# A change to a kernel

A Trainium2 kernel in Tile for eight cores. Each change is traced through the code before it is run; then its result is given, and at the end why.

## The reference

~~~python
import numpy as np
import jax
import jax.numpy as jnp
def _softmax(x, axis=-1):
    return jax.nn.softmax(x, axis=axis)
def _gelu(x):
    return jax.nn.gelu(x, approximate=True)
def _silu(x):
    return jax.nn.silu(x)
def _sigmoid(x):
    return jax.nn.sigmoid(x)
def _layernorm(x, axis=-1, eps=1e-05):
    m = jnp.mean(x, axis=axis, keepdims=True)
    v = jnp.var(x, axis=axis, keepdims=True)
    return (x - m) / jnp.sqrt(v + eps)
def _scatter_add(tgt, idx, src, axis=0):
    return tgt.at[idx].add(src)
def _segment_sum(src, seg, n):
    return jax.ops.segment_sum(src, seg, n)
kernel_name = 'mk_prb_d1_jaxref_r4_309c20'
def setup_float32(seed: int=0):
    np.random.seed(seed)
    _w = jnp.asarray
    def _L0_attn_setup():
        import jax, jax.numpy as jnp
        import numpy as np
        B, T, C = (8, 256, 512)
        def wkv(time_decay, time_first, k, v):
            w = -jnp.exp(time_decay)
            u = time_first
            b, t, c = k.shape
            k_t = jnp.transpose(k, (1, 0, 2))
            v_t = jnp.transpose(v, (1, 0, 2))
            def step(carry, kv):
                p, q, o = carry
                kt, vt = kv
                no = jnp.maximum(o, u + kt)
                A = jnp.exp(o - no)
                Bc = jnp.exp(u + kt - no)
                y = (A * p + Bc * vt) / (A * q + Bc)
                no2 = jnp.maximum(w + o, kt)
                A2 = jnp.exp(w + o - no2)
                B2 = jnp.exp(kt - no2)
                return ((A2 * p + B2 * vt, A2 * q + B2, no2), y)
            init = (jnp.zeros((b, c), k.dtype), jnp.zeros((b, c), k.dtype), jnp.full((b, c), -1e+38, k.dtype))
            _, y = jax.lax.scan(step, init, (k_t, v_t))
            return jnp.transpose(y, (1, 0, 2))
        key = jax.random.key(0)
        k1, k2, k3, k4, k5 = jax.random.split(key, 5)
        x = jax.random.normal(k1, (B, T, C), dtype=jnp.float32)
        W_rvk = jax.random.normal(k2, (3 * C, C), dtype=jnp.float32) / np.sqrt(C).astype(np.float32)
        W_out = jax.random.normal(k3, (C, C), dtype=jnp.float32) / np.sqrt(C).astype(np.float32)
        time_decay = jax.random.normal(k4, (C,), dtype=jnp.float32) * 0.1
        time_first = jax.random.normal(k5, (C,), dtype=jnp.float32) * 0.1
        return {'x': x, 'W_rvk': W_rvk, 'W_out': W_out, 'time_decay': time_decay, 'time_first': time_first}
    _L0_attn_in = _L0_attn_setup()
    def _L0_ffn_setup():
        import jax, jax.numpy as jnp
        import numpy as np
        B, S, H = (2, 512, 512)
        INTER = 256
        N_ROUTED = 8
        ZERO = 4
        TOTAL = N_ROUTED + ZERO
        TOP_K = 2
        SCALE = 1.5
        key = jax.random.key(0)
        k0, k1, k2, k3, k4, k5 = jax.random.split(key, 6)
        w = 0.02
        return {'hidden_states': jax.random.normal(k0, (B, S, H), jnp.float32), 'classifier_w': jax.random.normal(k1, (TOTAL, H), jnp.float32) * w, 'e_score_correction_bias': jax.random.normal(k2, (TOTAL,), jnp.float32) * w, 'gate_w': jax.random.normal(k3, (N_ROUTED, INTER, H), jnp.float32) * w, 'up_w': jax.random.normal(k4, (N_ROUTED, INTER, H), jnp.float32) * w, 'down_w': jax.random.normal(k5, (N_ROUTED, H, INTER), jnp.float32) * w}
    _L0_ffn_in = _L0_ffn_setup()
    _d = {'L0_attn_x': _L0_attn_in['x'], 'L0_attn_W_rvk': _L0_attn_in['W_rvk'], 'L0_attn_W_out': _L0_attn_in['W_out'], 'L0_attn_time_decay': _L0_attn_in['time_decay'], 'L0_attn_time_first': _L0_attn_in['time_first'], 'L0_ffn_classifier_w': _L0_ffn_in['classifier_w'], 'L0_ffn_e_score_correction_bias': _L0_ffn_in['e_score_correction_bias'], 'L0_ffn_gate_w': _L0_ffn_in['gate_w'], 'L0_ffn_up_w': _L0_ffn_in['up_w'], 'L0_ffn_down_w': _L0_ffn_in['down_w']}
    _x0 = _d['L0_attn_x']
    _d['L0_attn_x'] = jax.random.normal(jax.random.fold_in(jax.random.key(0), 1), (1, 2048, 512), dtype=_x0.dtype)
    del _x0
    return _d
def reference_float32(L0_attn_x, L0_attn_W_rvk, L0_attn_W_out, L0_attn_time_decay, L0_attn_time_first, L0_ffn_classifier_w, L0_ffn_e_score_correction_bias, L0_ffn_gate_w, L0_ffn_up_w, L0_ffn_down_w):
    def _L0_attn_ref(x, W_rvk, W_out, time_decay, time_first):
        import jax, jax.numpy as jnp
        import numpy as np
        B, T, C = (8, 256, 512)
        def wkv(time_decay, time_first, k, v):
            w = -jnp.exp(time_decay)
            u = time_first
            b, t, c = k.shape
            k_t = jnp.transpose(k, (1, 0, 2))
            v_t = jnp.transpose(v, (1, 0, 2))
            def step(carry, kv):
                p, q, o = carry
                kt, vt = kv
                no = jnp.maximum(o, u + kt)
                A = jnp.exp(o - no)
                Bc = jnp.exp(u + kt - no)
                y = (A * p + Bc * vt) / (A * q + Bc)
                no2 = jnp.maximum(w + o, kt)
                A2 = jnp.exp(w + o - no2)
                B2 = jnp.exp(kt - no2)
                return ((A2 * p + B2 * vt, A2 * q + B2, no2), y)
            init = (jnp.zeros((b, c), k.dtype), jnp.zeros((b, c), k.dtype), jnp.full((b, c), -1e+38, k.dtype))
            _, y = jax.lax.scan(step, init, (k_t, v_t))
            return jnp.transpose(y, (1, 0, 2))
        rvk = jnp.einsum('btc,dc->btd', x, W_rvk)
        r, v, k = jnp.split(rvk, 3, axis=-1)
        y = jax.nn.sigmoid(r) * wkv(time_decay, time_first, k, v)
        return jnp.einsum('btc,dc->btd', y, W_out)
    def _L0_ffn_ref(hidden_states, classifier_w, e_score_correction_bias, gate_w, up_w, down_w):
        import jax, jax.numpy as jnp
        import numpy as np
        B, S, H = (2, 512, 512)
        INTER = 256
        N_ROUTED = 8
        ZERO = 4
        TOTAL = N_ROUTED + ZERO
        TOP_K = 2
        SCALE = 1.5
        x = hidden_states
        total = classifier_w.shape[0]
        n_routed = gate_w.shape[0]
        logits = jnp.einsum('bsh,eh->bse', x, classifier_w)
        probs = jax.nn.softmax(logits, axis=-1)
        biased = probs + e_score_correction_bias
        _, idx = jax.lax.top_k(biased, TOP_K)
        rw = jnp.take_along_axis(probs, idx, axis=-1) * SCALE
        w_full = jnp.sum(jax.nn.one_hot(idx, total, dtype=x.dtype) * rw[..., None], axis=-2)
        g = jnp.einsum('bsh,eih->bsei', x, gate_w)
        u = jnp.einsum('bsh,eih->bsei', x, up_w)
        act = jax.nn.silu(g) * u
        expert_out = jnp.einsum('bsei,ehi->bseh', act, down_w)
        out = jnp.einsum('bse,bseh->bsh', w_full[..., :n_routed], expert_out)
        out = out + x * jnp.sum(w_full[..., n_routed:], axis=-1, keepdims=True)
        return out
    x = L0_attn_x
    xn = _layernorm(x, axis=-1)
    x = x + _L0_attn_ref(xn, L0_attn_W_rvk, L0_attn_W_out, L0_attn_time_decay, L0_attn_time_first) + _L0_ffn_ref(xn, L0_ffn_classifier_w, L0_ffn_e_score_correction_bias, L0_ffn_gate_w, L0_ffn_up_w, L0_ffn_down_w)
    return x
def setup_inputs():
    return {k: jnp.asarray(v).astype(jnp.bfloat16) for k, v in setup_float32(0).items()}
def reference(**inputs):
    out = reference_float32(**{k: v.astype(jnp.float32) for k, v in inputs.items()})
    return jax.tree.map(lambda v: v.astype(jnp.bfloat16), out)
~~~

## The kernel

This version passes the check below.

~~~python
from concourse import mybir
import concourse.bass as bass
from concourse.kernels.custom_comms.operand import get_peer_info
from concourse.libnrt import PhysicalAddress
from concourse.masks import make_identity
from concourse.replica_groups import logical_to_physical_core_id
AX = ("core_a", "core_b", "hbm")
ACT = mybir.ActivationFunctionType
ALU = mybir.AluOpType
ENG = mybir.EngineType
X = mybir.AxisListType.X
BF = mybir.dt.bfloat16
F32 = mybir.dt.float32
NEG = -1e38
T = 256
NE = 8
def input_shard_spec():
    return {"L0_attn_x": (None, AX, None)}
def kernel(tc, ins, outs):
    nc = tc.nc
    with (
        tc.sbuf_pool(name="c", bufs=1) as cp,
        tc.sbuf_pool(name="wk", bufs=3) as wk,
        tc.psum_pool(name="po", bufs=1) as po,
        tc.psum_pool(name="pg", bufs=2) as pg,
        tc.psum_pool(name="pm", bufs=2) as pm,
    ):
        with tc.manual_schedule(engines={ENG.PE, ENG.Activation, ENG.DVE, ENG.Pool}):
            body(tc, nc, ins, outs, cp, wk, po, pg, pm)
def body(tc, nc, ins, outs, cp, wk, po, pg, pm):
    V, S, G, PE = nc.vector, nc.scalar, nc.gpsimd, nc.tensor
    out = outs[0]
    x = ins["L0_attn_x"]
    w_rvk, w_out = ins["L0_attn_W_rvk"], ins["L0_attn_W_out"]
    gw, uw, dw = ins["L0_ffn_gate_w"], ins["L0_ffn_up_w"], ins["L0_ffn_down_w"]
    cw, eb = ins["L0_ffn_classifier_w"], ins["L0_ffn_e_score_correction_bias"]
    td, tf = ins["L0_attn_time_decay"], ins["L0_attn_time_first"]
    xr = x[0].rearrange("(a p) d -> p a d", p=128)
    xs = [cp.tile([128, 512], BF, name=f"xs{a}") for a in range(2)]
    small = cp.tile([12, 512], BF, name="small")
    tdr = cp.tile([4, 128], BF, name="tdr")
    tfr = cp.tile([4, 128], BF, name="tfr")
    ebb = cp.tile([128, 12], BF, name="ebb")
    nc.sync.dma_start(out=xs[0][:], in_=xr[:, 0, :])
    nc.sync.dma_start(out=xs[1][:], in_=xr[:, 1, :])
    G.dma_start(out=tdr[:], in_=td[:].rearrange("(a p) -> a p", p=128))
    S.preload_act_table(ACT.Exp)
    wvk = cp.tile([128, 4, 1024], BF, name="wvk")
    wr = cp.tile([128, 4, 512], BF, name="wr")
    wpr = [(wr, 0), (wvk, 0), (wvk, 512)]
    wo = cp.tile([128, 4, 512], BF, name="wo")
    nc.sync.dma_start_transpose(wvk[:], w_rvk[512:1536, :])
    nc.sync.dma_start_transpose(wr[:], w_rvk[0:512, :])
    gt = [cp.tile([128, 4, 512], BF, name=f"gt{e}") for e in range(NE // 2)]
    ut = [cp.tile([128, 4, 512], BF, name=f"ut{e}") for e in range(NE // 2)]
    d01 = cp.tile([128, 2, 2048], BF, name="d01")
    d23 = [cp.tile([128, 2, 1024], BF, name=f"d{e}") for e in (2, 3)]
    def load_g(e):
        nc.sync.dma_start_transpose(gt[e][:], gw[2 * e : 2 * e + 2].rearrange("e i h -> (e i) h"))
    def load_u(e):
        nc.sync.dma_start_transpose(ut[e][:], uw[2 * e : 2 * e + 2].rearrange("e i h -> (e i) h"))
    def load_d(t, e0, e1):
        nc.sync.dma_start_transpose(t[:], dw[e0:e1].rearrange("e h i -> (e h) i"))
    def dcols(e, j, c0, c1):
        t, e0 = (d01, 0) if e < 4 else (d23[e // 2 - 2], e // 2 * 2)
        return t[:, j, (e - e0) * 512 + c0 : (e - e0) * 512 + c1]
    load_g(0)
    load_u(0)
    gn = cp.tile([128, 4, 512], BF, name="gn")
    nc.sync.dma_start(out=gn[:], in_=gw[2:4].rearrange("e (a p) h -> p (e a) h", p=128))
    ident = cp.tile([128, 128], BF, name="ident")
    junk = cp.tile([128, 512], BF, name="junk")
    V.memset(junk[:], 1.0)
    make_identity(nc, ident[:])
    mhalf = cp.tile([128, 2], F32, name="mhalf")
    G.memset(mhalf[:], -0.5)
    revt = cp.tile([128, T], F32, name="revt")
    G.iota(revt[:], pattern=[[-1, T]], base=T - 1, channel_multiplier=0, allow_small_or_imprecise_dtypes=True)
    fwdt = cp.tile([128, T], F32, name="fwdt")
    G.iota(fwdt[:], pattern=[[1, T]], base=1, channel_multiplier=0, allow_small_or_imprecise_dtypes=True)
    G.dma_start(out=tfr[:], in_=tf[:].rearrange("(a p) -> a p", p=128))
    G.dma_start(out=small[:], in_=cw[:, :])
    G.dma_start(out=ebb[:], in_=eb[:].unsqueeze(0).to_broadcast([128, 12]))
    iota12 = cp.tile([128, 12], F32, name="iota12")
    G.iota(iota12[:], pattern=[[1, 12]], base=0, channel_multiplier=0, allow_small_or_imprecise_dtypes=True)
    tab = cp.tile([128, 3, 16], F32, name="tab")
    mytab = cp.tile([128, 3, 8], F32, name="mytab")
    wd = cp.tile([128, 4, 8], F32, name="wd")
    nloc = cp.tile([128, 4, T + 1], F32, name="nloc")
    G.memset(nloc[:, :, 0], NEG)
    G.memset(tab[:], 0.0)
    G.iota(tab[:, 0, 0:7], pattern=[[-T, 7]], base=6 * T, channel_multiplier=0, allow_small_or_imprecise_dtypes=True)
    G.memset(tab[:, 1, 0:7], 1.0)
    G.memset(tab[:, 2, 7:16], NEG)
    def warm(n):
        for i in range(n):
            pj = pm.tile([128, 512], F32, name="pt")
            PE.matmul(pj[:], junk[:, 0:128], junk[:], start=True, stop=True)
    warm(4)
    st = cp.tile([128, 2, 6], F32, name="st")
    mv = [cp.tile([128, 2], F32, name=f"mv{a}") for a in range(2)]
    var = cp.tile([128, 2], F32, name="var")
    rstd = cp.tile([128, 2], F32, name="rstd")
    xn = [cp.tile([128, 512], BF, name=f"xn{a}") for a in range(2)]
    tdt = cp.tile([128, 4], F32, name="tdt")
    cwt = cp.tile([128, 4, 12], BF, name="cwt")
    pt = pm.tile([128, 4, 256], BF, name="pt")
    PE.transpose(pt[:, 0, 0:4], tdr[:], ident[0:4, 0:4])
    warm(7)
    wdec = cp.tile([128, 4], F32, name="wdec")
    nwdec = cp.tile([128, 4], F32, name="nwdec")
    hu = cp.tile([128, 4], F32, name="hu")
    dk = cp.tile([128, 4, T], F32, name="dk")
    dkf = cp.tile([128, 4, T], F32, name="dkf")
    S.activation(nwdec[:], pt[:, 0, 0:4], ACT.Exp)
    S.mul(wdec[:], nwdec[:], -1.0)
    for c in range(4):
        S.activation(dk[:, c, :], revt[:], ACT.Copy, scale=wdec[:, c : c + 1])
    for c in range(2):
        S.activation(dkf[:, c, :], fwdt[:], ACT.Copy, scale=wdec[:, c : c + 1])
    for a in range(2):
        V.bn_stats(out=st[:, a, :], in_=xs[a][:])
    for a in range(2):
        V.bn_aggr(out=mv[a][:], in_=st[:, a, :])
    for a in range(2):
        V.tensor_scalar_add(var[:, a : a + 1], mv[a][:, 1:2], 1e-5)
    G.tensor_tensor(out=rstd[:], in0=var[:], in1=mhalf[:], op=ALU.pow)
    for a in range(2):
        V.tensor_scalar(out=xn[a][:], in0=xs[a][:], scalar1=mv[a][:, 0:1], scalar2=rstd[:, a : a + 1], op0=ALU.subtract, op1=ALU.mult)
    pid = G.partition_id()
    G.tensor_copy(mytab[:], tab[:, :, bass.ds(7 - pid, 8)])
    xnt = cp.tile([128, 4, T], BF, name="xnt")
    pts = [pm.tile([128, 4, 256], BF, name="pt") for _ in range(2)]
    for a in range(2):
        for c in range(4):
            PE.transpose(pts[c // 2][:, c % 2, a * 128 : (a + 1) * 128], xn[a][:, c * 128 : (c + 1) * 128], ident[:])
    V.tensor_copy(xnt[:, 0:2, :], pts[0][:, 0:2, :])
    S.copy(xnt[:, 2:4, :], pts[1][:, 0:2, :])
    for c in range(2, 4):
        S.activation(dkf[:, c, :], fwdt[:], ACT.Copy, scale=wdec[:, c : c + 1])
    for c in range(4):
        V.scalar_tensor_tensor(out=wd[:, c, :], in0=mytab[:, 0, :], scalar=wdec[:, c : c + 1], in1=mytab[:, 2, :], op0=ALU.mult, op1=ALU.add)
    ksb = cp.tile([128, 4, T], F32, name="ksb")
    vsb = cp.tile([128, 4, T], BF, name="vsb")
    thr = cp.tile([128, 4, T], BF, name="thr")
    def proj(i, h):
        ps = pg.tile([128, 2, T], F32, name="gu"[h])
        for j in range(2):
            w, d0 = wpr[i]
            d0 += (2 * h + j) * 128
            for c in range(4):
                PE.matmul(ps[:, j, :], w[:, c, d0 : d0 + 128], xnt[:, c, :], start=(c == 0), stop=(c == 3))
        return ps
    summ = cp.tile([128, 3, 4], F32, name="summ")
    nego = cp.tile([128, 4], F32, name="nego")
    kd = cp.tile([128, 4, T], F32, name="kd")
    ke = cp.tile([128, 4, T], F32, name="ke")
    scr = cp.tile([128, T], F32, name="scr")
    mc = cp.tile([128, 4, T], F32, name="mc")
    mx = cp.tile([128, 2], F32, name="mx")
    pr = cp.tile([128, 2, 12], F32, name="pr")
    sm = cp.tile([128, 2], F32, name="sm")
    bi = cp.tile([128, 2, 12], F32, name="bi")
    m8 = cp.tile([128, 2, 8], F32, name="m8")
    i8 = cp.tile([128, 2, 8], mybir.dt.uint32, name="i8")
    i8f = cp.tile([128, 2, 8], F32, name="i8f")
    wt = cp.tile([128, 2, 12], F32, name="wt")
    wt2 = cp.tile([128, 2, 12], F32, name="wt2")
    wtb = cp.tile([128, 2, 8], BF, name="wtb")
    wz = cp.tile([128, 2], F32, name="wz")
    mloc = cp.tile([128, 4, T], F32, name="mloc")
    def nscan(c):
        V.tensor_tensor_scan(out=nloc[:, c, 1:], data0=ksb[:, c, :], data1=wdec[:, c : c + 1].to_broadcast([128, T]), initial=NEG, op0=ALU.max, op1=ALU.add)
    for h in range(2):
        hs = slice(2 * h, 2 * h + 2)
        ps = proj(2, h)
        S.copy(ksb[:, hs, :], ps[:])
        G.tensor_tensor(out=mc[:, hs, :], in0=dkf[:, hs, :], in1=ksb[:, hs, :], op=ALU.subtract)
        for c in (2 * h, 2 * h + 1):
            V.tensor_tensor_reduce(out=kd[:, c, :], in0=ksb[:, c, :], in1=dk[:, c, :], scale=1.0, scalar=NEG, op0=ALU.add, op1=ALU.max, accum_out=summ[:, 0, c : c + 1])
        V.tensor_scalar_mul(nego[:, hs], summ[:, 0, hs], -1.0)
    def chunk_q(c):
        S.activation(ke[:, c, :], kd[:, c, :], ACT.Exp, bias=nego[:, c : c + 1], accum_out=summ[:, 1, c : c + 1])
    def chunk_p(h, ps):
        S.copy(vsb[:, 2 * h : 2 * h + 2, :], ps[:])
        for c in (2 * h, 2 * h + 1):
            V.tensor_tensor_reduce(out=scr[:], in0=ke[:, c, :], in1=vsb[:, c, :], scale=1.0, scalar=0.0, op0=ALU.mult, op1=ALU.add, accum_out=summ[:, 2, c : c + 1])
    pt = pm.tile([128, 4, 256], BF, name="pt")
    for c in range(4):
        PE.transpose(pt[:, c, 0:12], small[0:12, c * 128 : (c + 1) * 128], ident[0:12, 0:12])
    PE.transpose(pt[:, 0, 16:20], tfr[:], ident[0:4, 0:4])
    V.tensor_copy(tdt[:], pt[:, 0, 16:20])
    V.tensor_copy(cwt[:], pt[:, :, 0:12])
    G.tensor_tensor(out=hu[:], in0=nwdec[:], in1=tdt[:], op=ALU.subtract)
    G.tensor_scalar_mul(hu[:], hu[:], 0.5)
    chunk_q(0)
    chunk_q(1)
    nscan(0)
    chunk_p(0, proj(1, 0))
    chunk_q(2)
    chunk_q(3)
    vps = proj(1, 1)
    lg = pm.tile([128, 4, 128], F32, name="pt")
    for a in range(2):
        for c in range(4):
            PE.matmul(lg[:, a, 0:12], xnt[:, c, a * 128 : (a + 1) * 128], cwt[:, c, :], start=(c == 0), stop=(c == 3))
    nscan(1)
    V.tensor_reduce(out=mx[:], in_=lg[:, 0:2, 0:12], axis=X, op=ALU.max, negate=True)
    chunk_p(1, vps)
    for a in range(2):
        S.activation(pr[:, a, :], lg[:, a, 0:12], ACT.Exp, bias=mx[:, a : a + 1], accum_out=sm[:, a : a + 1])
    allsum = cp.tile([128, 8, 12], F32, name="allsum")
    with tc.collective(replica_groups=[list(range(8))], shared_outs=[allsum[:]], sems=1) as cc:
        (recv,) = cc.sems
        cc.remote_dma_broadcast_einops(allsum[:], summ[:].rearrange("p a b -> p (a b)"), remote_sem=recv, repeat="R p f -> S p R f")
        cc.wait_inc(recv, 16, acquire=[allsum[:]])
    load_u(1)
    load_g(2)
    load_u(2)
    load_d(d01, 0, 4)
    load_g(3)
    load_u(3)
    load_d(d23[0], 4, 6)
    nc.sync.dma_start_transpose(wo[:], w_out[:, :])
    load_d(d23[1], 6, 8)
    for h in range(2):
        ps = proj(0, h)
        S.activation(thr[:, 2 * h : 2 * h + 2, :], ps[:], ACT.Tanh, scale=0.5)
    for c in range(2, 4):
        nscan(c)
    for h in range(2):
        hs = slice(2 * h, 2 * h + 2)
        G.tensor_tensor(out=mloc[:, hs, :], in0=nloc[:, hs, 0:T], in1=ksb[:, hs, :], op=ALU.subtract)
    def route_a():
        V.reciprocal(sm[:], sm[:])
        for a in range(2):
            V.tensor_scalar_mul(pr[:, a, :], pr[:, a, :], sm[:, a : a + 1])
        V.tensor_add(bi[:], pr[:], ebb[:].unsqueeze(1).to_broadcast([128, 2, 12]))
        for a in range(2):
            V.max(out=m8[:, a, :], in_=bi[:, a, :])
        V.tensor_scalar_mul(pr[:], pr[:], 1.5)
        for a in range(2):
            V.max_index(out=i8[:, a, :], in_max=m8[:, a, :], in_values=bi[:, a, :])
    def route_b():
        for a in range(2):
            V.scalar_tensor_tensor(out=wt[:, a, :], in0=iota12[:], scalar=i8f[:, a, 0:1], in1=pr[:, a, :], op0=ALU.is_equal, op1=ALU.mult)
            V.scalar_tensor_tensor(out=wt2[:, a, :], in0=iota12[:], scalar=i8f[:, a, 1:2], in1=pr[:, a, :], op0=ALU.is_equal, op1=ALU.mult)
        V.tensor_add(wt[:], wt[:], wt2[:])
    def route_c():
        V.tensor_copy(wtb[:], wt[:, :, 0:8])
        V.tensor_reduce(out=wz[:], in_=wt[:, :, 8:12], axis=X, op=ALU.add)
    res = [cp.tile([128, 512], F32, name=f"res{a}") for a in range(2)]
    def residual(a):
        G.tensor_scalar_mul(res[a][:], xn[a][:], wz[:, a : a + 1])
        G.tensor_tensor(out=res[a][:], in0=res[a][:], in1=xs[a][:], op=ALU.add)
    wbc = cp.tile([128, NE, T], BF, name="wbc")
    def bcast(e2):
        pb = pm.tile([128, 2, T], F32, name="pt")
        for j in range(2):
            for a in range(2):
                PE.matmul(pb[:, j, a * 128 : (a + 1) * 128], wtb[:, a, 2 * e2 + j : 2 * e2 + j + 1].to_broadcast([128, 128]), ident[:], start=True, stop=True)
        return e2, pb
    def bcast_out(e2, pb):
        S.copy(wbc[:, 2 * e2 : 2 * e2 + 2, :], pb[:])
    acc = [po.tile([128, 512], F32, name=f"acc{a}") for a in range(2)]
    def half_up(e, w, tag, t0, n):
        ps = pg.tile([128, 2, T], F32, name=tag)
        for j in range(2):
            i0 = (e % 2) * 256 + j * 128
            for c in range(4):
                PE.matmul(ps[:, j, 0:n], w[:, c, i0 : i0 + 128], xnt[:, c, t0 : t0 + n], start=(c == 0), stop=(c == 3))
        return ps
    def gate(e, t0=0, n=T):
        return half_up(e, gt[e // 2], "g", t0, n)
    def up(e, t0=0, n=T):
        return half_up(e, ut[e // 2], "u", t0, n)
    def gate_up(e, t0=0, n=T):
        return e, gate(e, t0, n), up(e, t0, n), t0, n
    def act_silu(e, pgt, put, t0, n, last=None):
        s = wk.tile([128, 2, T], BF, name="s")
        h = wk.tile([128, 2, T], BF, name="h")
        S.activation(s[:, :, 0:n], pgt[:, :, 0:n], ACT.Silu)
        V.tensor_mul(h[:, :, 0:n], put[:, :, 0:n], s[:, :, 0:n])
        return weigh(e, h, t0, n, last)
    def weigh(e, h, t0, n, last=None):
        ac = wk.tile([128, 2, T], BF, name="ac", bufs=9)
        (last or G).tensor_tensor(out=ac[:, :, 0:n], in0=h[:, :, 0:n], in1=wbc[:, e, t0 : t0 + n].unsqueeze(1).to_broadcast([128, 2, n]), op=ALU.mult)
        return e, ac, t0, n
    def tanh_act(e, pgt, put, t0, n):
        th = wk.tile([128, 2, T], BF, name="th")
        ub = wk.tile([128, 2, T], BF, name="ub")
        S.activation(th[:], pgt[:], ACT.Tanh, scale=0.5)
        S.activation(ub[:], put[:], ACT.Copy, scale=0.5)
        return e, pgt, th, ub
    def tanh_mul(e, pgt, th, ub):
        h = wk.tile([128, 2, T], BF, name="h")
        V.scalar_tensor_tensor(out=h[:], in0=th[:], scalar=1.0, in1=pgt[:], op0=ALU.add, op1=ALU.mult)
        V.tensor_mul(h[:], h[:], ub[:])
        return e, h, 0, T
    banks = [(acc[0], 0, 0, 512), (acc[1], 1, 0, 256)]
    def down(e, ac, t0, n, b, stop=False):
        start = e == 0
        ps, a, c0, c1 = banks[b]
        o = a * 128 - t0
        for j in range(2):
            PE.matmul(ps[:, 0 : c1 - c0], ac[:, j, o : o + 128], dcols(e, j, c0, c1), start=start and j == 0, stop=stop and j == 1)
    def down2(x):
        for b in range(len(banks)):
            down(*x, b)
    def wout(b):
        ps, a, c0, c1 = banks[b]
        for c in range(4):
            PE.matmul(ps[:, 0 : c1 - c0], yt[a][:, c, :], wo[:, c, c0:c1], start=False, stop=False)
    asv = allsum[:].rearrange("p r (a c) -> p a c r", a=3)
    oc = cp.tile([128, 4, 8], F32, name="oc")
    O = cp.tile([128, 4], F32, name="O")
    ec = cp.tile([128, 4, 8], F32, name="ec")
    qc = cp.tile([128, 4, 8], F32, name="qc")
    qc2 = cp.tile([128, 4, 8], F32, name="qc2")
    P0 = cp.tile([128, 4], F32, name="P0")
    Q0 = cp.tile([128, 4], F32, name="Q0")
    pfull = cp.tile([128, 4, T + 1], BF, name="pfull")
    qfull = cp.tile([128, 4, T + 1], BF, name="qfull")
    m = cp.tile([128, 4, T], F32, name="m")
    a2 = cp.tile([128, 4, T], BF, name="a2")
    b2 = cp.tile([128, 4, T], BF, name="b2")
    bv = cp.tile([128, 4, T], BF, name="bv")
    sg = cp.tile([128, 4, T], BF, name="sg")
    t1 = cp.tile([128, 4, T], BF, name="t1")
    t2 = cp.tile([128, 4, T], F32, name="t2")
    rec = cp.tile([128, 4, T], F32, name="rec")
    t3 = cp.tile([128, 4, T], BF, name="t3")
    r1 = cp.tile([128, 4, T], F32, name="r1")
    r2 = cp.tile([128, 4, T], F32, name="r2")
    yt = [cp.tile([128, 4, 128], BF, name=f"yt{a}") for a in range(2)]
    def decays_m(h):
        for c in (2 * h, 2 * h + 1):
            V.scalar_tensor_tensor(out=m[:, c, :], in0=mc[:, c, :], scalar=O[:, c : c + 1], in1=mloc[:, c, :], op0=ALU.add, op1=ALU.max)
    def decays(h):
        hs = slice(2 * h, 2 * h + 2)
        S.activation(r1[:, hs, :], m[:, hs, :], ACT.Relu)
        S.activation(b2[:, hs, :], r1[:, hs, :], ACT.Exp, scale=-1.0)
        S.activation(r2[:, hs, :], m[:, hs, :], ACT.Relu, scale=-1.0)
        S.activation(a2[:, hs, :], r2[:, hs, :], ACT.Exp, scale=-1.0)
        G.tensor_tensor(out=bv[:, hs, :], in0=b2[:, hs, :], in1=vsb[:, hs, :], op=ALU.mult)
    def bonus(c):
        S.activation(sg[:, c, :], m[:, c, :], ACT.Tanh, bias=hu[:, c : c + 1], scale=0.5)
    def scan_q(c):
        V.tensor_tensor_scan(out=qfull[:, c, 1:], data0=a2[:, c, :], data1=b2[:, c, :], initial=Q0[:, c : c + 1], op0=ALU.mult, op1=ALU.add)
    def scan_p(c):
        V.tensor_tensor_scan(out=pfull[:, c, 1:], data0=a2[:, c, :], data1=bv[:, c, :], initial=P0[:, c : c + 1], op0=ALU.mult, op1=ALU.add)
        G.tensor_tensor(out=t1[:, c, :], in0=pfull[:, c, 0:T], in1=vsb[:, c, :], op=ALU.subtract)
    def mix_den():
        V.tensor_scalar(out=sg[:], in0=sg[:], scalar1=0.5, scalar2=0.5, op0=ALU.mult, op1=ALU.add)
        V.scalar_tensor_tensor(out=t2[:], in0=qfull[:, :, 0:T], scalar=-1.0, in1=sg[:], op0=ALU.add, op1=ALU.mult)
        S.activation(t2[:], t2[:], ACT.Copy, bias=1.0)
    def mix(a):
        ts = slice(a * 128, a * 128 + 128)
        V.tensor_mul(t1[:, :, ts], t1[:, :, ts], sg[:, :, ts])
        V.tensor_add(t1[:, :, ts], t1[:, :, ts], vsb[:, :, ts])
        V.tensor_mul(t3[:, :, ts], t1[:, :, ts], thr[:, :, ts])
        V.tensor_mul(yt[a][:], t3[:, :, ts], rec[:, :, ts])
    g0 = gate_up(0)
    pw = [pm.tile([128, 2, 512], BF, name="pt") for _ in range(2)]
    for c in range(4):
        for a in range(4):
            PE.transpose(pw[c // 2][:, c % 2, a * 128 : (a + 1) * 128], gn[:, a, c * 128 : (c + 1) * 128], ident[:])
    g1 = gate_up(1)
    x0 = tanh_act(*g0)
    for h in range(2):
        S.copy(gt[1][:, 2 * h : 2 * h + 2, :], pw[h][:])
    route_a()
    V.tensor_add(oc[:], asv[:, 0], wd[:])
    V.tensor_copy(i8f[:], i8[:])
    V.tensor_reduce(out=O[:], in_=oc[:], axis=X, op=ALU.max)
    V.tensor_sub(oc[:], oc[:], O[:].unsqueeze(2).to_broadcast([128, 4, 8]))
    decays_m(0)
    S.activation(r1[:, 0:2, :], m[:, 0:2, :], ACT.Relu)
    S.activation(b2[:, 0:2, :], r1[:, 0:2, :], ACT.Exp, scale=-1.0)
    G.tensor_tensor(out=bv[:, 0:2, :], in0=b2[:, 0:2, :], in1=vsb[:, 0:2, :], op=ALU.mult)
    S.activation(ec[:], oc[:], ACT.Exp)
    G.tensor_tensor(out=ec[:], in0=ec[:], in1=mytab[:, 1, :].unsqueeze(1).to_broadcast([128, 4, 8]), op=ALU.mult)
    G.tensor_tensor(out=qc[:], in0=ec[:], in1=asv[:, 1], op=ALU.mult)
    G.tensor_tensor(out=qc2[:], in0=ec[:], in1=asv[:, 2], op=ALU.mult)
    G.tensor_scalar(out=thr[:], in0=thr[:], scalar1=0.5, scalar2=0.5, op0=ALU.mult, op1=ALU.add)
    x1 = tanh_act(*g1)
    S.activation(r2[:, 0:2, :], m[:, 0:2, :], ACT.Relu, scale=-1.0)
    S.activation(a2[:, 0:2, :], r2[:, 0:2, :], ACT.Exp, scale=-1.0)
    h0 = tanh_mul(*x0)
    route_b()
    route_c()
    h1 = tanh_mul(*x1)
    decays_m(1)
    V.tensor_reduce(out=Q0[:], in_=qc[:], axis=X, op=ALU.add)
    V.tensor_reduce(out=P0[:], in_=qc2[:], axis=X, op=ALU.add)
    g2 = gate_up(2)
    b0 = bcast(0)
    b1 = bcast(1)
    bcast_out(*b0)
    G.tensor_copy(qfull[:, :, 0], Q0[:])
    G.tensor_copy(pfull[:, :, 0], P0[:])
    a0 = weigh(*h0)
    bcast_out(*b1)
    a1 = weigh(*h1)
    x2 = tanh_act(*g2)
    decays(1)
    scan_q(0)
    scan_q(1)
    h2 = tanh_mul(*x2)
    a2_ = weigh(*h2)
    g3 = gate_up(3)
    scan_p(0)
    scan_p(1)
    x3 = tanh_act(*g3)
    for c in range(4):
        bonus(c)
    scan_q(2)
    scan_q(3)
    h3 = tanh_mul(*x3)
    a3_ = weigh(*h3)
    S.preload_act_table(ACT.Silu)
    mix_den()
    scan_p(2)
    scan_p(3)
    b2_ = bcast(2)
    b3_ = bcast(3)
    bcast_out(*b2_)
    g4 = gate_up(4)
    a4_ = act_silu(*g4)
    V.reciprocal(rec[:], t2[:])
    bcast_out(*b3_)
    down2(a0)
    down2(a1)
    g5 = gate_up(5)
    mix(0)
    a5_ = act_silu(*g5, last=V)
    down2(a2_)
    down2(a3_)
    banks.append((pm.tile([128, 512], F32, name="pt"), 1, 256, 512))
    for x in (a0, a1, a2_, a3_):
        down(*x, 2)
    for a in range(2):
        residual(a)
    of = [[cp.tile([128, 256], BF, name=f"of{a}{i}") for i in range(2)] for a in range(2)]
    g6 = gate_up(6)
    a6_ = act_silu(*g6, last=V)
    mix(1)
    down(*a4_, 0)
    g70 = gate_up(7, 0, 128)
    a70 = act_silu(*g70, last=V)
    down(*a5_, 0)
    wout(0)
    g71 = gate_up(7, 128, 128)
    a71 = act_silu(*g71, last=V)
    down(*a6_, 0)
    down(*a70, 0, stop=True)
    for h in range(2):
        V.tensor_add(of[0][h][:], acc[0][:, h * 256 : h * 256 + 256], res[0][:, h * 256 : h * 256 + 256])
    for b in (1, 2):
        down(*a4_, b)
        down(*a5_, b)
        wout(b)
        down(*a6_, b)
        down(*a71, b, stop=True)
        V.tensor_add(of[1][b - 1][:], banks[b][0][:, 0:256], res[1][:, b * 256 - 256 : b * 256])
    pieces = ((0, 0), (0, 1), (1, 0), (1, 1))
    groups = ((1, 4), (4, 8))
    every = [[cp.tile([128, r1 - r0, 256], BF, name=f"every{i}{r0}") for r0, r1 in groups] for i in range(len(pieces))]
    outv = out[0].rearrange("(r a p) d -> a p r d", r=8, a=2)
    with tc.collective(replica_groups=[list(range(8))], shared_outs=[t[:] for ts in every for t in ts], sems=2 * len(pieces)) as cc:
        for arm in tc.SwitchCoreId([ENG.Pool, ENG.SP], n=128):
            rank = arm.logical % 8
            base = arm.logical - rank
            def place(r):
                return PhysicalAddress.from_phys(logical_to_physical_core_id(base + r, arm.node_id_4))
            to = get_peer_info(arm.pa, place(0))
            if rank == 0:
                cc.wait_entry_barrier(synchronizes=[t[:] for ts in every for t in ts])
            for i, (a, h) in enumerate(pieces):
                cols = slice(h * 256, h * 256 + 256)
                if rank == 0:
                    nc.sync.dma_start(out=outv[a, :, 0, cols], in_=of[a][h][:])
                for k, (r0, r1) in enumerate(groups):
                    sem = cc.sems[2 * i + k]
                    if rank == 0:
                        total = sum(bin(get_peer_info(place(r), place(0)).peer_dma_mask).count("1") for r in range(r0, r1))
                        cc.wait_inc(sem, total, acquire=[every[i][k][:]])
                        nc.sync.dma_start(out=outv[a, :, r0:r1, cols], in_=every[i][k][:])
                    elif r0 <= rank < r1:
                        cc.remote_dma(
                            every[i][k][:, rank - r0, :],
                            of[a][h][:],
                            remote_sem=sem,
                            pid=to.peer_pid,
                            routing_id=to.peer_routing_id,
                            dma_engine_mask=to.peer_dma_mask,
                        )
~~~

## The check

Each version is built for the chip and then run in the instruction-level simulator with its race detector on. The run must end, and the outputs must be finite and agree with the reference within bounds. A version can fail by a data race, a semaphore race, a deadlock, NaN or inf, wrong values, a read of memory that it has not written, or a refusal by the build. The simulator fills memory that was never written with NaN and refuses most reads of bytes that still belong to an earlier tile. Tile gives a tile its slot at its first write; tiles of one tag take their slots in the order in which the code first writes them, while other ready work may be reordered; a deadlock over slots is found when the kernel is built.

## Change 1, to the kernel above

~~~diff
--- before.py
+++ after.py
@@ -427,7 +427,7 @@
     bcast_out(*b2_)
     g4 = gate_up(4)
     a4_ = act_silu(*g4)
-    V.reciprocal(rec[:], t2[:])
+    G.tensor_tensor(out=rec[:], in0=t2[:], in1=mhalf[:, 0:1].unsqueeze(1).to_broadcast([128, 4, T]), op=ALU.pow)
     bcast_out(*b3_)
     down2(a0)
     down2(a1)
~~~

### Trace

1. The diff has one hunk. `V.reciprocal(rec[:], t2[:])` leaves the VectorE queue. In its place, `G.tensor_tensor(out=rec[:], in0=t2[:], in1=mhalf[:, 0:1]..., op=ALU.pow)` enters the GpSimd queue. It touches `rec` and `t2`, both F32 [128,4,256] in SBUF, and `mhalf`, F32 [128,2]. No PSUM bank, semaphore or pool tag is added, and no tile is new.

2. Is the new operand legal in shape? `mhalf[:, 0:1]` is [128,1]. `.unsqueeze(1)` makes it [128,1,1], and `to_broadcast([128, 4, T])` makes it [128,4,256], which matches `t2[:]` and `rec[:]`. The same `unsqueeze(1)...to_broadcast` form feeds a GpSimd multiply with `mytab[:, 1, :]`. All dtypes are F32 and every start is at partition 0. The Trainium skill bars GpSimd only from PSUM, and `t2`, `rec` and `mhalf` all come from `cp`, an SBUF pool. `ALU.pow` on GpSimd already serves `rstd`. The operand form closes.

3. Are the bytes written first? `G.memset(mhalf[:], -0.5)` fills both columns near the start, and nothing rewrites them. `t2` gets its last write in `mix_den()`, from `S.activation(t2[:], t2[:], ACT.Copy, bias=1.0)`, which the code places before the new line. The new line writes all of `rec`, and `mix(0)` reads it afterwards through `rec[:, :, ts]`. Tile derives the cross-engine semaphores from these accesses, so no stale read and no race appears.

4. Can the GpSimd queue lock up? Before the pow it holds the `t1` subtractions of `scan_p(2)` and `scan_p(3)`, then the `weigh` of `a4_`. That `weigh` needs `wbc` from `bcast_out(*b2_)` and `h` from VectorE. Both are issued earlier and neither needs `rec`. The pow needs only `t2`. After it, `mix(0)` on VectorE waits for GpSimd, and the later `act_silu(*g5, last=V)` sits behind `mix(0)`. GpSimd has nothing between the pow and `residual(a)`, which needs only `wz`, `xn` and `xs`. No cycle forms. The pow may be slow, but that costs only time.

5. Which value does the new line give? The removed line gave 1/t2. The new one gives t2 to the power -0.5, that is 1/sqrt(t2). Does anything compensate? `mix` computes `t1*sg + vsb`, multiplies by `thr`, and then by `rec` once: `V.tensor_mul(yt[a][:], t3[:, :, ts], rec[:, :, ts])`. `t2` is not squared anywhere: it is `(qfull - 1) * sg`, plus 1.0. The reference divides by `A * q + Bc`. With sg = A/(A+Bc), the normalised denominator is 1 + (q-1)*sg, which is exactly t2. The result is therefore too large by a factor sqrt(t2) wherever t2 exceeds 1.

6. Is t2 near 1, so that the factor would hide? On core 0 at t=0, `Q0` is 0 and `O` is about NEG, so sg is 0, t2 is 1 and the factor is 1. In later trips the decay is about exp(-1) per step, because `time_decay` has scale 0.1. With equal keys q tends to 1/(1-0.368) = 1.58; random keys spread it from about 1 to 3. The gate sg is a sigmoid of o-u-k, typically 0.5 to 0.7. A middle trip with q=1.7 and sg=0.6 gives t2=1.42, and sqrt(1.42)=1.19. The last trip, t=255, has the same stationary behaviour, and so do the other cores.

7. How much reaches the output? `wkv` averages unit-scale values, giving roughly 0.65 rms. The sigmoid gate brings it to about 0.35, and `W_out` scaled by 1/sqrt(C) keeps that size. An excess near 19% is about 0.06 to 0.07 rms, on outputs of rms about 1.2: some 5%, with single elements off by a few tenths. That is well above bf16 rounding of about 0.4%. The exact bounds are not printed.

8. Could NaN come first? q is non-negative and sg lies in [0,1], so 1+(q-1)*sg does not go materially negative. It stays near or above the v-term's weight, so the pow gets a positive base and finite results follow.

9. Weighing: the access, order and legality checks all close. The remaining fault is certain on every schedule: the exponent of -0.5 turns the division by the denominator into a division by its square root. The run should end with finite outputs whose attention part is about a fifth too large. The only doubt is how loose the unprinted bounds are. The forecast is wrong values.

Verdict before the run: it gives wrong values (chance of passing: 5 in 100).

### Result

The version gave wrong values.

~~~text
AssertionError: relative error 5.057371e-02 > 2e-2
assert 0.0505737133762803 < 0.02
~~~

## Trying a fix

Step 5 found it: `mhalf` is -0.5, so `rec` becomes 1/sqrt(t2) instead of 1/t2. The message's 5.057371e-02 is the relative error of the too-large attention part, against the bound 2e-2. The GpSimd pow needs an exponent of -1.0.

~~~diff
--- before.py
+++ after.py
@@ -75,4 +75,6 @@
     mhalf = cp.tile([128, 2], F32, name="mhalf")
     G.memset(mhalf[:], -0.5)
+    mone = cp.tile([128, 1], F32, name="mone")
+    G.memset(mone[:], -1.0)
     revt = cp.tile([128, T], F32, name="revt")
     G.iota(revt[:], pattern=[[-1, T]], base=T - 1, channel_multiplier=0, allow_small_or_imprecise_dtypes=True)
@@ -428,5 +430,5 @@
     g4 = gate_up(4)
     a4_ = act_silu(*g4)
-    G.tensor_tensor(out=rec[:], in0=t2[:], in1=mhalf[:, 0:1].unsqueeze(1).to_broadcast([128, 4, T]), op=ALU.pow)
+    G.tensor_tensor(out=rec[:], in0=t2[:], in1=mone[:].unsqueeze(1).to_broadcast([128, 4, T]), op=ALU.pow)
     bcast_out(*b3_)
     down2(a0)
~~~

With `mone` at -1.0 the pow yields 1/t2, the factor that `mix` multiplies in once, and `rstd` keeps its -0.5. The new tile takes one F32 per partition, padded to 32 bytes, in a pool whose tiles add up to roughly 200 KiB of about 208. Its memset precedes the pow on GpSimd, and the queue order that ran before stays. A second, hidden value error is unlikely. Chance of passing: 95 in 100.

The patched version passed the check.

The run confirms that a GpSimd pow with exponent -1.0 brings the outputs within the bound; the patched version was not run on a chip. The patch cures the fault and keeps the move to GpSimd. It gives up only one small tile and one memset. The other pow, for `rstd`, rightly keeps `mhalf`. The forecast's "in a pool whose tiles add up to roughly 200 KiB" is false: `c` holds about 180 KiB, and only `c` and `wk` together reach about 200. The message's 5.057371e-02 is also not the relative error of the attention part, which is near 19% by the trace's estimate; it is that of the whole output, which the attention part causes.

## Why change 1 failed

The deciding rule comes from the code: `mix` needs `t2` to the power -1, because `t2` is the plain denominator and `rec` is multiplied in once. Before the change, `V.reciprocal(rec[:], t2[:])` gave that power by its own definition, with no exponent constant to choose.

A chip would be harmed too: the exponent is in the program, so it would compute the same wrong power (not run).

The trace in hindsight. Step 5 decided it, and it holds: it set the power against the single multiplication in `mix` and showed that `t2` is not squared. The recounts hold as well: 1/(1-0.368) = 1.58; 1 + 0.7·0.6 = 1.42; sqrt(1.42) = 1.19; 0.19·0.35 = 0.067, and 0.067/1.2 = 5.6%, near the measured error.

Steps 6 and 7 rested on estimated typical values of q, sg and the output size, and on bounds that were not printed. The message settles that doubt: the error is about two and a half times the limit. The finite error also agrees with step 8. The patched version passed with only the exponent changed, so no second fault was hidden behind the first.

To carry over. When an operation is replaced by a power with a constant borrowed from elsewhere, read the constant's value and follow the result to its use, to see whether the exponent there is the one wanted. Legal operands and sound order say nothing about that.
